# A change to a kernel

A Trainium2 kernel in Tile for eight cores. Each change is traced through the code before it is run; then its result is given, and at the end why.

## The inputs

From the reference program:

~~~python
kernel_name = 'mk_sandwich_d1_jaxref_r4_087db0'
_drawn_inputs = setup_float32
def setup_float32(seed: int=0):
    np.random.seed(seed)
    _w = jnp.asarray
    def _L0_attn_setup():
        import jax, jax.numpy as jnp
        import numpy as np
        N_EMBED = 512
        N_HEAD = 16
        HEAD_DIM = N_EMBED // N_HEAD
        def _rotate(x):
            x1, x2 = jnp.split(x, 2, axis=-1)
            return jnp.concatenate((-x2, x1), axis=-1)
        key = jax.random.key(0)
        k1, k2, k3 = jax.random.split(key, 3)
        B, T = (2, 512)
        x = jax.random.normal(k1, (B, T, N_EMBED), dtype=jnp.float32)
        w_attn = jax.random.normal(k2, ((N_HEAD + 2) * HEAD_DIM, N_EMBED), dtype=jnp.float32) * 0.02
        w_out = jax.random.normal(k3, (N_EMBED, N_EMBED), dtype=jnp.float32) * 0.02
        return {'x': x, 'w_attn': w_attn, 'w_out': w_out}
    _L0_attn_in = _L0_attn_setup()
    def _L0_ffn_setup():
        import jax, jax.numpy as jnp
        import numpy as np
        key = jax.random.key(0)
        k1, k2, k3, k4 = jax.random.split(key, 4)
        B, S, D_IN, D_OUT = (4, 1024, 512, 512)
        x = jax.random.normal(k1, (B, S, D_IN), dtype=jnp.float32)
        weight = jax.random.normal(k2, (D_OUT, D_IN), dtype=jnp.float32) * 0.02
        scale_weight = jax.random.uniform(k3, (D_OUT,), dtype=jnp.float32, minval=0.5, maxval=1.5)
        bias = jax.random.normal(k4, (D_OUT,), dtype=jnp.float32) * 0.02
        return {'x': x, 'weight': weight, 'scale_weight': scale_weight, 'bias': bias}
    _L0_ffn_in = _L0_ffn_setup()
    _d = {'L0_attn_x': _L0_attn_in['x'], 'L0_attn_w_attn': _L0_attn_in['w_attn'], 'L0_attn_w_out': _L0_attn_in['w_out'], 'L0_ffn_weight': _L0_ffn_in['weight'], 'L0_ffn_scale_weight': _L0_ffn_in['scale_weight'], 'L0_ffn_bias': _L0_ffn_in['bias']}
    _x0 = _d['L0_attn_x']
    _d['L0_attn_x'] = jax.random.normal(jax.random.fold_in(jax.random.key(0), 1), (1, 2048, 512), dtype=_x0.dtype)
    del _x0
    return _d
def setup_float32(seed=0):
    import zlib
    import numpy as np
    out = dict(_drawn_inputs(seed))
    spreads = {}
    factors = {}
    for name, (base, spread) in spreads.items():
        noise = np.random.default_rng([zlib.crc32(name.encode()), seed]).standard_normal(out[name].shape)
        drawn = base * np.exp(spread * noise) if base else spread * noise
        out[name] = jnp.asarray(drawn.astype(out[name].dtype))
    for name, factor in factors.items():
        out[name] = (out[name] * factor).astype(out[name].dtype)
    return out
def setup_inputs():
    return {k: jnp.asarray(v).astype(jnp.bfloat16) for k, v in setup_float32(0).items()}
~~~

## The kernel

This version passes the check below.

~~~python
import heapq
import numpy as np
import ml_dtypes
from concourse import mybir
import concourse.bass as bass
from concourse.libnrt import PhysicalAddress, get_dma_mask_from_physical, logical_to_physical_core_id
BF = mybir.dt.bfloat16
F32 = mybir.dt.float32
ACTF = mybir.ActivationFunctionType
ALU = mybir.AluOpType
ENG = mybir.EngineType
GROUPS = [list(range(8))]
PSUM = bass.MemoryType.PSUM
EPS = 1e-5
SCALE = 32.0 ** -0.5
CHUNKS = [(0, 0, 64), (0, 64, 64), (1, 0, 64), (1, 64, 32), (1, 96, 32)]
def input_shard_spec():
    return {"L0_attn_x": (None, ("core_a", "core_b", "hbm"), None)}
def _tables():
    d = 32
    pos = np.asarray(10000.0 ** ((-2.0 * np.arange(0, d, 2) - 1.0) / d), dtype=np.float32)
    ang = np.arange(2048, dtype=np.float32)[:, None] * pos[None, :]
    rot = np.concatenate((ang, ang), axis=-1)
    cos, sin = np.cos(rot), np.sin(rot)
    tab = np.stack([np.tile(cos.T, (4, 1)), np.tile(sin.T, (4, 1))])
    tab = tab.reshape(2, 128, 8, 2, 128).transpose(2, 1, 3, 0, 4).reshape(8, 128, 512)
    rm = np.zeros((128, 128), np.float32)
    for m in range(128):
        if m % 32 < 16:
            rm[m + 16, m] = -1.0
        else:
            rm[m - 16, m] = 1.0
    mats = np.concatenate([np.eye(128, dtype=np.float32), rm], axis=1)
    pair = []
    for nb in (2, 4):
        q = 128 // nb
        pair.append((np.arange(128)[:, None] % q == np.arange(128)[None, :] % q).astype(np.float32) / nb)
    return (tab.astype(ml_dtypes.bfloat16), mats.astype(ml_dtypes.bfloat16), np.concatenate(pair, axis=1))
def kernel(tc, ins, outs):
    nc = tc.nc
    x = ins["L0_attn_x"]
    wa = ins["L0_attn_w_attn"]
    wo = ins["L0_attn_w_out"]
    wf = ins["L0_ffn_weight"]
    sw = ins["L0_ffn_scale_weight"]
    bi = ins["L0_ffn_bias"]
    out = outs[0]
    tab_np, mats_np, pair_np = _tables()
    tab_d = nc.inline_tensor(tab_np, name="rope_tab")
    mats_d = nc.inline_tensor(mats_np, name="id_rot")
    pair_d = nc.inline_tensor(pair_np, name="pairs")
    with (
        tc.tile_pool(name="sb", bufs=1) as sb,
        tc.tile_pool(name="wk", bufs=2) as wk,
        tc.tile_pool(name="ps", bufs=1, space=PSUM) as ps,
    ):
        every = sb.tile([128, 8, 320], BF, name="every")
        rbs = [sb.tile([128, 8, 4 * qc], BF, name=f"rb{n}") for n, (_, _, qc) in enumerate(CHUNKS)]
        with tc.collective(
            replica_groups=GROUPS,
            shared_outs=[every[:]] + [rb[:] for rb in rbs],
            sems=1 + len(CHUNKS),
        ) as cc:
            with tc.manual_schedule(engines={ENG.PE, ENG.Activation, ENG.DVE, ENG.Pool, ENG.SP}):
                _body(tc, nc, sb, wk, ps, cc, every, rbs, x, wa, wo, wf, sw, bi, out, tab_d, mats_d, pair_d)
def _body(tc, nc, sb, wk, ps, cc, every, rbs, x, wa, wo, wf, sw, bi, out, tab_d, mats_d, pair_d):
    xr = x[0]
    mats = sb.tile([128, 256], BF, name="mats")
    ident, rotm = mats[:, 0:128], mats[:, 128:256]
    xs = [sb.tile([128, 512], BF, name=f"xs{t}") for t in range(2)]
    wkv = sb.tile([64, 512], BF, name="wkv")
    wq = [sb.tile([128, 512], BF, name=f"wq{g}") for g in range(4)]
    tab = sb.tile([128, 2, 2, 128], BF, name="tab")
    pairm = sb.tile([128, 256], F32, name="pairm")
    won = sb.tile([128, 4, 512], BF, name="won")
    wfn = sb.tile([128, 4, 512], BF, name="wfn")
    swt = sb.tile([128, 4], BF, name="swt")
    ball = sb.tile([128, 512], BF, name="ball")
    nc.scalar.dma_start(out=mats[:], in_=mats_d[:, :])
    nc.sync.dma_start(out=xs[0][:], in_=xr[0:128, :])
    nc.sync.dma_start(out=wkv[:], in_=wa[512:576, :])
    nc.sync.dma_start(out=xs[1][:], in_=xr[128:256, :])
    for g in range(4):
        nc.sync.dma_start(out=wq[g][:], in_=wa[g * 128:(g + 1) * 128, :])
    pid = nc.scalar.partition_id()
    nc.scalar.dma_start(out=tab[:].rearrange("p a b c -> p (a b c)"), in_=tab_d[bass.ds(pid, 1)].rearrange("o p f -> (o p) f"))
    nc.sync.dma_start(out=won[:], in_=wo.rearrange("(t p) i -> p t i", p=128))
    nc.sync.dma_start(out=wfn[:], in_=wf.rearrange("(t p) i -> p t i", p=128))
    nc.sync.dma_start(out=pairm[:], in_=pair_d[:, :])
    with nc.allow_non_contiguous_dma(reason="512 scale values, one per weight row"):
        nc.sync.dma_start(out=swt[:], in_=sw.rearrange("(t p) -> p t", p=128))
    nc.sync.dma_start(out=ball[:], in_=bi.rearrange("(o f) -> o f", o=1).to_broadcast([128, 512]))
    xes = {}
    for n, (t, qo, qc) in enumerate(CHUNKS):
        nb, W = 128 // qc, 4 * qc
        xe = sb.tile([128, W], BF, name=f"xe{n}")
        for cb in range(nb):
            nc.sync.dma_start(out=xe[cb * qc:(cb + 1) * qc, :], in_=xr[t * 128 + qo:t * 128 + qo + qc, cb * W:(cb + 1) * W])
        xes[n] = xe
    ones = sb.tile([128, 32], BF, name="ones")
    nc.vector.memset(ones[:], 1.0)
    zero = sb.tile([1, 512], BF, name="zero")
    nc.vector.memset(zero[:], 0.0)
    mask = sb.tile([128, 2], F32, name="mask")
    for i in range(4):
        nc.gpsimd.memset(mask[32 * i:32 * i + 32, 0:1], 1.0 - i % 2)
        nc.gpsimd.memset(mask[32 * i:32 * i + 32, 1:2], float(i % 2))
    kz = [sb.tile([128, 16, 128], BF, name=f"kz{pr}") for pr in range(2)]
    vs = sb.tile([128, 16, 32], BF, name="vs")
    vpid = nc.vector.partition_id()
    mhalf = sb.tile([128, 1], F32, name="mhalf")
    nc.vector.memset(mhalf[:], -0.5)
    warm = sb.tile([128, 8], F32, name="warm")
    nc.scalar.activation(warm[:], ones[:, 0:8], ACTF.Exp)
    def misc(shape, dt, name):
        return ps.tile(shape, dt, name=name, tag="misc", bufs=2)
    def rsqrt_of(v, name):
        r = wk.tile([128, 1], F32, name=name)
        nc.gpsimd.tensor_tensor(r[:], v, mhalf[:], ALU.pow)
        return r
    wqT = sb.tile([128, 4, 4, 128], BF, name="wqT")
    wkT = sb.tile([128, 4, 4, 32], BF, name="wkT")
    wvT = sb.tile([128, 4, 32], BF, name="wvT")
    xnT = sb.tile([128, 4, 256], BF, name="xnT")
    QT = sb.tile([128, 2, 4, 128], BF, name="QT")
    mine = sb.tile([128, 320], BF, name="mine")
    def ln_tile(t):
        st = wk.tile([128, 6], F32, name="st")
        nc.vector.bn_stats(st[:], xs[t][:])
        mv = wk.tile([128, 2], F32, name="xmv")
        nc.vector.bn_aggr(mv[:], st[:])
        ve = wk.tile([128, 1], F32, name="ve")
        nc.vector.tensor_scalar_add(ve[:], mv[:, 1:2], EPS)
        rs = rsqrt_of(ve[:], "rs")
        return mv, rs
    def xn_tile(t, mv, rs):
        xn = wk.tile([128, 512], BF, name="xn")
        nc.vector.tensor_scalar(xn[:], xs[t][:], mv[:, 0:1], rs[:, 0:1], ALU.subtract, ALU.mult)
        return xn
    def xT_tile(t, xn):
        px = misc([128, 4, 128], BF, "px")
        for c in range(4):
            nc.tensor.transpose(px[:, c, :], xn[:, c * 128:(c + 1) * 128], ident)
        nc.scalar.copy(xnT[:, 0:2, t * 128:(t + 1) * 128], px[:, 0:2])
        nc.vector.tensor_copy(xnT[:, 2:4, t * 128:(t + 1) * 128], px[:, 2:4])
    def xt(t, c):
        return xnT[:, c, t * 128:(t + 1) * 128]
    def wq_T(g, eng):
        pw = misc([128, 4, 128], BF, "pw")
        for c in range(4):
            nc.tensor.transpose(pw[:, c, :], wq[g][:, c * 128:(c + 1) * 128], ident)
        if eng:
            nc.vector.tensor_copy(wqT[:, g], pw[:])
        else:
            nc.scalar.copy(wqT[:, g], pw[:])
    def kv_mm(t):
        kv = ps.tile([128, 2, 512], F32, name="kv", tag="sc", bufs=2)
        for c in range(4):
            nc.tensor.matmul(kv[:, 0, 0:128], wkT[:, c].rearrange("p r d -> p (r d)"), xt(t, c), start=c == 0, stop=c == 3)
        for c in range(4):
            nc.tensor.matmul(kv[:, 1, 0:32], xt(t, c), wvT[:, c], start=c == 0, stop=c == 3)
        return kv
    def k_rope(t, kv):
        cos, sin = tab[:, t, 0, :], tab[:, t, 1, :]
        ka = wk.tile([128, 128], BF, name="ka")
        nc.vector.tensor_copy(ka[:], kv[:, 0, 0:128])
        nc.tensor.matmul(kv[:, 0, 256:384], rotm, ka[:], start=True, stop=True)
        nc.scalar.copy(mine[:, 256 + t * 32:288 + t * 32], kv[:, 1, 0:32])
        k1 = wk.tile([128, 128], BF, name="k1")
        k2 = wk.tile([128, 128], BF, name="k2")
        nc.vector.tensor_tensor(k1[:], ka[:], cos, ALU.mult)
        nc.vector.tensor_tensor(k2[:], kv[:, 0, 256:384], sin, ALU.mult)
        nc.vector.tensor_tensor(mine[:, t * 128:(t + 1) * 128], k1[:], k2[:], ALU.add)
    def q_mm(t):
        qp = ps.tile([128, 2, 512], F32, name="qp", tag="sc", bufs=2)
        for g in range(4):
            for c in range(4):
                nc.tensor.matmul(qp[:, 0, g * 128:(g + 1) * 128], wqT[:, g, c, :], xt(t, c), start=c == 0, stop=c == 3)
        return qp
    def q_rope(t, qp):
        qa = wk.tile([128, 4, 128], BF, name="qa")
        nc.scalar.copy(qa[:], qp[:, 0, :].rearrange("p (g q) -> p g q", g=4))
        nc.tensor.matmul(qp[:, 1, :], rotm, qa[:].rearrange("p g q -> p (g q)"), start=True, stop=True)
        q1 = wk.tile([128, 4, 128], BF, name="q1")
        q2 = wk.tile([128, 4, 128], BF, name="q2")
        cb = tab[:, t, 0, :].unsqueeze(1).to_broadcast([128, 4, 128])
        sbc = tab[:, t, 1, :].unsqueeze(1).to_broadcast([128, 4, 128])
        nc.vector.tensor_tensor(q1[:], qa[:], cb, ALU.mult)
        nc.vector.tensor_tensor(q2[:], qp[:, 1, :].rearrange("p (g q) -> p g q", g=4), sbc, ALU.mult)
        nc.vector.tensor_tensor(QT[:, t], q1[:], q2[:], ALU.add)
    l0 = ln_tile(0)
    pk = misc([128, 4, 64], BF, "pk")
    for c in range(4):
        nc.tensor.transpose(pk[:, c, :], wkv[:, c * 128:(c + 1) * 128], ident[0:64, 0:64])
    for rep in range(4):
        nc.scalar.copy(wkT[:, :, rep, :], pk[:, :, 0:32])
    l1 = ln_tile(1)
    xn0 = xn_tile(0, *l0)
    nc.vector.tensor_copy(wvT[:], pk[:, :, 32:64])
    xT_tile(0, xn0)
    xn1 = xn_tile(1, *l1)
    kv0 = kv_mm(0)
    xT_tile(1, xn1)
    k_rope(0, kv0)
    kv1 = kv_mm(1)
    wq_T(0, 0)
    k_rope(1, kv1)
    inc = cc.remote_dma_broadcast_einops(every[:], mine[:], remote_sem=cc.sems[0], repeat="R p f -> S p R f")
    cc.wait_inc(cc.sems[0], inc, acquire=[every[:]])
    wq_T(1, 1)
    wq_T(2, 0)
    wq_T(3, 1)
    qp0 = q_mm(0)
    q_rope(0, qp0)
    qp1 = q_mm(1)
    q_rope(1, qp1)
    def kT(kb, pr, ii):
        return kz[pr][64 * ii:64 * ii + 64, kb, :]
    def vv(kb):
        return vs[:, kb, :]
    def spread(j, src):
        kk = src[:, 0:256].rearrange("p (b k) -> p b k", b=2)
        for pr in range(2):
            nc.vector.tensor_scalar(kz[pr][:, 2 * j:2 * j + 2, :], kk, mask[:, pr:pr + 1], None, ALU.mult)
        nc.vector.tensor_copy(vs[:, 2 * j:2 * j + 2, :], src[:, 256:320].rearrange("p (b d) -> p b d", b=2))
    spread(0, mine)
    for j in range(1, 8):
        spread(j, every[:, bass.ds((vpid + j) & 7, 1), :].rearrange("p o f -> p (o f)"))
    woT = sb.tile([128, 4, 512], BF, name="woT")
    wfT = sb.tile([128, 4, 512], BF, name="wfT")
    bc = sb.tile([128, 512], F32, name="bc")
    preps = {}
    def prep_bias():
        st = wk.tile([128, 6], F32, name="wst")
        nc.vector.bn_stats(st[:], ball[:])
        mv = wk.tile([128, 2], F32, name="wmv")
        nc.vector.bn_aggr(mv[:], st[:])
        nc.vector.tensor_scalar(bc[:], ball[:], mv[:, 0:1], None, ALU.subtract)
        yield 1
    def prep_weights():
        for src, dst in ((won, woT), (wfn, wfT)):
            if src is wfn:
                for t in range(4):
                    nc.vector.tensor_scalar(wfn[:, t], wfn[:, t], swt[:, t:t + 1], None, ALU.mult)
            for c in range(4):
                pw = misc([128, 4, 128], BF, "pw2")
                for t in range(4):
                    nc.tensor.transpose(pw[:, t, :], src[:, t, c * 128:(c + 1) * 128], ident)
                flat = pw[:].rearrange("p t o -> p (t o)")
                st = wk.tile([128, 6], F32, name="wst")
                nc.vector.bn_stats(st[:], flat)
                mv = wk.tile([128, 2], F32, name="wmv")
                nc.vector.bn_aggr(mv[:], st[:])
                nc.vector.tensor_scalar(dst[:, c], flat, mv[:, 0:1], None, ALU.subtract)
                yield 2
    def pair(nb):
        return pairm[:, (nb // 2 - 1) * 128:(nb // 2) * 128]
    def prep_chunk(n):
        t, qo, qc = CHUNKS[n]
        nb, W = 128 // qc, 4 * qc
        xc0 = sb.tile([128, W], F32, name=f"xc0_{n}")
        mean = sb.tile([128, 1], F32, name=f"mean{n}")
        bl = sb.tile([128, W], F32, name=f"bl{n}")
        for cb in range(nb):
            p = slice(cb * qc, (cb + 1) * qc)
            nc.gpsimd.tensor_copy(bl[p, :], bc[p, cb * W:(cb + 1) * W])
        st = wk.tile([128, 6], F32, name="wst")
        nc.vector.bn_stats(st[:], xes[n][:])
        mv = wk.tile([128, 2], F32, name="wmv")
        nc.vector.bn_aggr(mv[:], st[:])
        yield 2
        pm = misc([128, 1], F32, "pm")
        nc.tensor.matmul(pm[:], pair(nb), mv[:, 0:1], start=True, stop=True)
        nc.vector.tensor_copy(mean[:], pm[:])
        nc.vector.tensor_scalar(xc0[:], xes[n][:], mean[:, 0:1], None, ALU.subtract)
        preps[n] = xc0, mean, bl
        yield 1
    def inv_rms(v, qc, name, psum=False, tail=False):
        nb, W = 128 // qc, 4 * qc
        acc = wk.tile([128, 1], F32, name="ssq")
        if psum and not tail:
            st = wk.tile([128, 6], F32, name="est")
            nc.vector.bn_stats(st[:], v)
            mv = wk.tile([128, 2], F32, name="emv")
            nc.vector.bn_aggr(mv[:], st[:])
            nc.vector.tensor_scalar(acc[:], mv[:, 0:1], mv[:, 0:1], mv[:, 1:2], ALU.mult, ALU.add)
        elif psum:
            jk = wk.tile([128, W], F32, name="jk")
            nc.scalar.activation(jk[:], v, ACTF.Square, scale=float(W) ** -0.5, accum_out=acc[:])
        else:
            jk = wk.tile([128, W], F32, name="jk")
            nc.vector.scalar_tensor_tensor(jk[:], v, 1.0 / W, v, ALU.mult, ALU.mult, accum_out=acc[:])
        pm = misc([128, 1], F32, "pm")
        return acc, pm, name
    def finish_rms(h, nb):
        acc, pm, name = h
        nc.tensor.matmul(pm[:], pair(nb), acc[:], start=True, stop=True)
        ve = wk.tile([128, 1], F32, name="eve")
        nc.vector.tensor_scalar_add(ve[:], pm[:], EPS)
        return rsqrt_of(ve[:], name)
    def epilogue(n, acc):
        t, qo, qc = CHUNKS[n]
        nb, W = 128 // qc, 4 * qc
        rc = wk.tile([128, W], F32, name="rc")
        nc.vector.reciprocal(rc[:], acc[:, 1, :])
        at = sb.tile([128, 4, qc], BF, name=f"at{n}")
        nc.vector.tensor_tensor(at[:].rearrange("p g q -> p (g q)"), acc[:, 0, :], rc[:], ALU.mult)
        yield 3
        xc0, mean, bl = preps[n]
        y = misc([128, W], F32, "y")
        for g in range(4):
            for cb in range(nb):
                p = slice(cb * qc, (cb + 1) * qc)
                nc.tensor.matmul(y[p, :], at[:, g, :], woT[:, g, cb * W:(cb + 1) * W], start=g == 0, stop=g == 3)
        h = inv_rms(y[:], qc, "r1", psum=True, tail=n == len(CHUNKS) - 1)
        yield 2
        r1 = finish_rms(h, nb)
        xc = wk.tile([128, W], BF, name="xc")
        nc.vector.scalar_tensor_tensor(xc[:], y[:], r1[:, 0:1], xc0[:], ALU.mult, ALU.add)
        h = inv_rms(xc[:], qc, "r2")
        yield 3
        J = W // 128
        pt = misc([128, J, 128], BF, "pxt")
        for j in range(J):
            nc.tensor.transpose(pt[:, j, :], xc[:, j * 128:(j + 1) * 128], ident)
        xcT = wk.tile([128, J, 128], BF, name="xcT")
        nc.vector.tensor_copy(xcT[:], pt[:])
        yield 1
        r2 = finish_rms(h, nb)
        x1 = wk.tile([128, W], F32, name="x1")
        nc.vector.tensor_scalar(x1[:], xc[:], mean[:, 0:1], None, ALU.add)
        z = misc([128, W], F32, "z")
        for c in range(4):
            ci, j = divmod(c, J)
            for cb in range(nb):
                p = slice(cb * qc, (cb + 1) * qc)
                nc.tensor.matmul(z[p, :], xcT[:, j, ci * qc:(ci + 1) * qc], wfT[:, c, cb * W:(cb + 1) * W], start=c == 0, stop=c == 3)
        zt = wk.tile([128, W], F32, name="zt")
        nc.vector.scalar_tensor_tensor(zt[:], z[:], r2[:, 0:1], bl[:], ALU.mult, ALU.add)
        h = inv_rms(zt[:], qc, "r3")
        yield 3
        r3 = finish_rms(h, nb)
        ot = sb.tile([128, W], BF, name=f"ot{n}")
        nc.vector.scalar_tensor_tensor(ot[:], zt[:], r3[:, 0:1], x1[:], ALU.mult, ALU.add)
        send(n, ot)
    def send(n, ot):
        t, qo, qc = CHUNKS[n]
        nb, W = 128 // qc, 4 * qc
        rb = rbs[n]
        sem = cc.sems[1 + n]
        orow = out[0].rearrange("(r q) d -> q r d", r=8)
        q0 = t * 128 + qo
        for arm in tc.SwitchCoreId([ENG.Pool, ENG.SP], n=128):
            r = arm.logical % 8
            root = logical_to_physical_core_id(arm.logical - r, arm.node_id_4)
            if r:
                pa = PhysicalAddress.from_phys(root, node_id=arm.node_id_4)
                cc.remote_dma(
                    rb[:, r, :], ot[:], remote_sem=sem, pid=pa.pnc, routing_id=pa.rid,
                    dma_engine_mask=get_dma_mask_from_physical(arm.pa.phys, root),
                )
            else:
                cc.wait_entry_barrier(synchronizes=[rb[:]])
                tot = 0
                for rr in range(1, 8):
                    src = logical_to_physical_core_id(arm.logical + rr, arm.node_id_4)
                    tot += bin(get_dma_mask_from_physical(src, root)).count("1")
                for cb in range(nb):
                    p = slice(cb * qc, (cb + 1) * qc)
                    cs = slice(cb * W, (cb + 1) * W)
                    nc.sync.dma_start(out=orow[q0:q0 + qc, 0, cs], in_=ot[p, :])
                cc.wait_inc(sem, tot, acquire=[rb[:]])
                for cb in range(nb):
                    p = slice(cb * qc, (cb + 1) * qc)
                    cs = slice(cb * W, (cb + 1) * W)
                    nc.sync.dma_start(out=orow[q0:q0 + qc, 1:8, cs], in_=rb[p, 1:8, :])
    stream = []
    for n, (t, qo, qc) in enumerate(CHUNKS):
        nk = 128 // qc
        for kg in range(16 // nk):
            for pr in range(2):
                stream.append((n, kg, pr, kg == 16 // nk - 1 and pr == 1))
    accs = {}
    def scores(k):
        n, kg, pr, _ = stream[k]
        t, qo, qc = CHUNKS[n]
        N, nk = 4 * qc, 128 // qc
        s = ps.tile([128, 2, 512], F32, name="s", tag="sc", bufs=2)
        for kk in range(nk):
            for ii in range(2):
                nc.tensor.matmul(
                    s[:, ii, kk * N:(kk + 1) * N],
                    kT(kg * nk + kk, pr, ii),
                    QT[64 * ii:64 * ii + 64, t, :, qo:qo + qc],
                    start=True, stop=True,
                )
        return s
    def gather(n, k, pt, which):
        _, kg, pr, _ = stream[k]
        qc = CHUNKS[n][2]
        N, nk = 4 * qc, 128 // qc
        for kk in range(nk):
            for ii in range(2):
                i = pr + 2 * ii
                kb = kg * nk + kk
                yield (accs[n][32 * i:32 * i + 32, which, :], ones[:] if which else vv(kb), pt[:, ii, kk * N:(kk + 1) * N], i)
    def accumulate(*lists):
        lists = [list(v) for v in lists]
        for j in range(max(len(v) for v in lists)):
            for v in lists:
                for dst, w, p, i in v[j // 2 * 2:j // 2 * 2 + 2] if j % 2 == 0 else ():
                    nc.tensor.matmul(dst, w, p, start=False, stop=False, tile_position=(0, 32 * i))
    heap = []
    seq = [0]
    def run_bg(k):
        while heap and heap[0][0] <= k:
            due, _, g = heapq.heappop(heap)
            d = next(g, None)
            if d is not None:
                seq[0] += 1
                heapq.heappush(heap, (max(due, k) + d, seq[0], g))
    def start_bg(k, g):
        seq[0] += 1
        heapq.heappush(heap, (k, seq[0], g))
    start_bg(1, prep_weights())
    start_bg(2, prep_bias())
    u0 = 0
    for n, (t, qo, qc) in enumerate(CHUNKS):
        start_bg(max(u0 - 4, 4), prep_chunk(n))
        u0 += qc // 4
    U = len(stream)
    held = None
    sq = {0: scores(0)}
    for k in range(U):
        n, kg, pr, last = stream[k]
        if k == 0:
            sq[1] = scores(1)
        s = sq.pop(k)
        pt = wk.tile([128, 2, 512], BF, name="pt", bufs=4)
        nc.scalar.activation(pt[:], s[:], ACTF.Exp, scale=SCALE)
        if k + 2 < U:
            sq[k + 2] = scores(k + 2)
        if n not in accs:
            accs[n] = ps.tile([128, 2, 4 * CHUNKS[n][2]], F32, name="acc", tag="acc", bufs=2)
            nc.tensor.matmul(accs[n][:].rearrange("p a f -> p (a f)"), zero[:, 0:128], zero[:, 0:8 * CHUNKS[n][2]], start=True, stop=False)
        if held is not None:
            accumulate(gather(n, k, pt, 0), gather(*held, 1))
        else:
            accumulate(gather(n, k, pt, 0))
        held = (n, k, pt)
        if last:
            accumulate(gather(*held, 1))
            held = None
            nc.tensor.matmul(accs[n][:].rearrange("p a f -> p (a f)"), zero[:, 0:128], zero[:, 0:8 * CHUNKS[n][2]], start=False, stop=True)
            g = epilogue(n, accs[n])
            d = next(g)
            seq[0] += 1
            heapq.heappush(heap, (k + d, seq[0], g))
        run_bg(k)
    while heap:
        run_bg(heap[0][0])
~~~

## The check

Each version is built for the chip and then run in the instruction-level simulator with its race detector on. The run must end, and the outputs must be finite and agree with the reference within bounds. A version can fail by a data race, a semaphore race, a deadlock, NaN or inf, wrong values, a read of memory that it has not written, or a refusal by the build. The simulator fills memory that was never written with NaN and refuses most reads of bytes that still belong to an earlier tile. Tile gives a tile its slot at its first write; tiles of one tag take their slots in the order in which the code first writes them, while other ready work may be reordered; a deadlock over slots is found when the kernel is built. The race detector takes semaphore waits and drains, with what follows from them, as order. Queue order serves between TensorE's matmuls and transposes, except in the row-tile case below; on another engine it does not order a compute instruction's write after an earlier compute instruction's read, whatever the distance. It also counts as data races, when nothing orders them, two engines on one PSUM bank and 32-partition quadrant, reads included; two matmuls from different row tiles of one tiling mode into one bank and quadrant; and two Pool instructions in which different Q7 cores both read or both write the same 16 partitions, the cores being counted from each operand's start partition. A wait on an engine's compute instruction covers its earlier compute instructions. Most reads of SBUF or PSUM bytes last written under another tensor's name are refused, padding included.

## Change 1, to the kernel above

~~~diff
--- before.py
+++ after.py
@@ -14,6 +14,8 @@
 EPS = 1e-5
 SCALE = 32.0 ** -0.5
 CHUNKS = [(0, 0, 64), (0, 64, 64), (1, 0, 64), (1, 64, 32), (1, 96, 32)]
+GROUPS_Q = [(0, 0, 128), (1, 0, 64), (1, 64, 32), (1, 96, 32)]
+GROUP_OF = [0, 0, 1, 2, 3]
 def input_shard_spec():
     return {"L0_attn_x": (None, ("core_a", "core_b", "hbm"), None)}
 def _tables():
@@ -55,11 +57,11 @@
         tc.tile_pool(name="ps", bufs=1, space=PSUM) as ps,
     ):
         every = sb.tile([128, 8, 320], BF, name="every")
-        rbs = [sb.tile([128, 8, 4 * qc], BF, name=f"rb{n}") for n, (_, _, qc) in enumerate(CHUNKS)]
+        rbs = [sb.tile([128, 8, 4 * qc], BF, name=f"rb{n}") for n, (_, _, qc) in enumerate(GROUPS_Q)]
         with tc.collective(
             replica_groups=GROUPS,
             shared_outs=[every[:]] + [rb[:] for rb in rbs],
-            sems=1 + len(CHUNKS),
+            sems=1 + len(GROUPS_Q),
         ) as cc:
             with tc.manual_schedule(engines={ENG.PE, ENG.Activation, ENG.DVE, ENG.Pool, ENG.SP}):
                 _body(tc, nc, sb, wk, ps, cc, every, rbs, x, wa, wo, wf, sw, bi, out, tab_d, mats_d, pair_d)
@@ -76,14 +78,29 @@
     wfn = sb.tile([128, 4, 512], BF, name="wfn")
     swt = sb.tile([128, 4], BF, name="swt")
     ball = sb.tile([128, 512], BF, name="ball")
+    ones = sb.tile([128, 32], BF, name="ones")
+    nc.vector.memset(ones[:], 1.0)
+    warm = sb.tile([128, 8], F32, name="warm")
+    nc.scalar.activation(warm[:], ones[:, 0:8], ACTF.Exp)
+    zero = sb.tile([128, 512], BF, name="zero")
+    nc.gpsimd.memset(zero[:], 0.0)
+    mhalf = sb.tile([128, 1], F32, name="mhalf")
+    nc.vector.memset(mhalf[:], -0.5)
+    mask = sb.tile([128, 2], F32, name="mask")
+    for i in range(4):
+        nc.vector.memset(mask[32 * i:32 * i + 32, 0:1], 1.0 - i % 2)
+        nc.vector.memset(mask[32 * i:32 * i + 32, 1:2], float(i % 2))
+    kz = [sb.tile([128, 16, 128], BF, name=f"kz{pr}") for pr in range(2)]
+    vs = sb.tile([128, 16, 32], BF, name="vs")
+    nc.sync.dma_start(out=xs[0][:], in_=xr[0:128, :])
     nc.scalar.dma_start(out=mats[:], in_=mats_d[:, :])
-    nc.sync.dma_start(out=xs[0][:], in_=xr[0:128, :])
     nc.sync.dma_start(out=wkv[:], in_=wa[512:576, :])
     nc.sync.dma_start(out=xs[1][:], in_=xr[128:256, :])
     for g in range(4):
         nc.sync.dma_start(out=wq[g][:], in_=wa[g * 128:(g + 1) * 128, :])
-    pid = nc.scalar.partition_id()
-    nc.scalar.dma_start(out=tab[:].rearrange("p a b c -> p (a b c)"), in_=tab_d[bass.ds(pid, 1)].rearrange("o p f -> (o p) f"))
+    pid = nc.gpsimd.partition_id()
+    nc.gpsimd.dma_start(out=tab[:].rearrange("p a b c -> p (a b c)"), in_=tab_d[bass.ds(pid, 1)].rearrange("o p f -> (o p) f"))
+    vpid = nc.vector.partition_id()
     nc.sync.dma_start(out=won[:], in_=wo.rearrange("(t p) i -> p t i", p=128))
     nc.sync.dma_start(out=wfn[:], in_=wf.rearrange("(t p) i -> p t i", p=128))
     nc.sync.dma_start(out=pairm[:], in_=pair_d[:, :])
@@ -91,27 +108,15 @@
         nc.sync.dma_start(out=swt[:], in_=sw.rearrange("(t p) -> p t", p=128))
     nc.sync.dma_start(out=ball[:], in_=bi.rearrange("(o f) -> o f", o=1).to_broadcast([128, 512]))
     xes = {}
-    for n, (t, qo, qc) in enumerate(CHUNKS):
+    for n, (t, qo, qc) in enumerate(GROUPS_Q):
         nb, W = 128 // qc, 4 * qc
+        if nb == 1:
+            xes[n] = xs[t]
+            continue
         xe = sb.tile([128, W], BF, name=f"xe{n}")
         for cb in range(nb):
             nc.sync.dma_start(out=xe[cb * qc:(cb + 1) * qc, :], in_=xr[t * 128 + qo:t * 128 + qo + qc, cb * W:(cb + 1) * W])
         xes[n] = xe
-    ones = sb.tile([128, 32], BF, name="ones")
-    nc.vector.memset(ones[:], 1.0)
-    zero = sb.tile([1, 512], BF, name="zero")
-    nc.vector.memset(zero[:], 0.0)
-    mask = sb.tile([128, 2], F32, name="mask")
-    for i in range(4):
-        nc.gpsimd.memset(mask[32 * i:32 * i + 32, 0:1], 1.0 - i % 2)
-        nc.gpsimd.memset(mask[32 * i:32 * i + 32, 1:2], float(i % 2))
-    kz = [sb.tile([128, 16, 128], BF, name=f"kz{pr}") for pr in range(2)]
-    vs = sb.tile([128, 16, 32], BF, name="vs")
-    vpid = nc.vector.partition_id()
-    mhalf = sb.tile([128, 1], F32, name="mhalf")
-    nc.vector.memset(mhalf[:], -0.5)
-    warm = sb.tile([128, 8], F32, name="warm")
-    nc.scalar.activation(warm[:], ones[:, 0:8], ACTF.Exp)
     def misc(shape, dt, name):
         return ps.tile(shape, dt, name=name, tag="misc", bufs=2)
     def rsqrt_of(v, name):
@@ -127,7 +132,7 @@
     def ln_tile(t):
         st = wk.tile([128, 6], F32, name="st")
         nc.vector.bn_stats(st[:], xs[t][:])
-        mv = wk.tile([128, 2], F32, name="xmv")
+        mv = sb.tile([128, 2], F32, name=f"xmv{t}")
         nc.vector.bn_aggr(mv[:], st[:])
         ve = wk.tile([128, 1], F32, name="ve")
         nc.vector.tensor_scalar_add(ve[:], mv[:, 1:2], EPS)
@@ -137,6 +142,10 @@
         xn = wk.tile([128, 512], BF, name="xn")
         nc.vector.tensor_scalar(xn[:], xs[t][:], mv[:, 0:1], rs[:, 0:1], ALU.subtract, ALU.mult)
         return xn
+    def spin(m, n=512):
+        w = misc([128, 512], F32, "spin")
+        for _ in range(m):
+            nc.tensor.matmul(w[:, 0:n], zero[:, 0:128], zero[:, 0:n], start=True, stop=True)
     def xT_tile(t, xn):
         px = misc([128, 4, 128], BF, "px")
         for c in range(4):
@@ -153,67 +162,90 @@
             nc.vector.tensor_copy(wqT[:, g], pw[:])
         else:
             nc.scalar.copy(wqT[:, g], pw[:])
-    def kv_mm(t):
+    def k_mm(t):
         kv = ps.tile([128, 2, 512], F32, name="kv", tag="sc", bufs=2)
         for c in range(4):
             nc.tensor.matmul(kv[:, 0, 0:128], wkT[:, c].rearrange("p r d -> p (r d)"), xt(t, c), start=c == 0, stop=c == 3)
+        return kv
+    def v_mm(t, kv):
         for c in range(4):
             nc.tensor.matmul(kv[:, 1, 0:32], xt(t, c), wvT[:, c], start=c == 0, stop=c == 3)
-        return kv
-    def k_rope(t, kv):
-        cos, sin = tab[:, t, 0, :], tab[:, t, 1, :]
+    def k_copy(kv):
         ka = wk.tile([128, 128], BF, name="ka")
-        nc.vector.tensor_copy(ka[:], kv[:, 0, 0:128])
+        nc.scalar.copy(ka[:], kv[:, 0, 0:128])
+        return ka
+    def k_rot(t, kv, ka):
         nc.tensor.matmul(kv[:, 0, 256:384], rotm, ka[:], start=True, stop=True)
         nc.scalar.copy(mine[:, 256 + t * 32:288 + t * 32], kv[:, 1, 0:32])
+        cos, sin = tab[:, t, 0, :], tab[:, t, 1, :]
         k1 = wk.tile([128, 128], BF, name="k1")
         k2 = wk.tile([128, 128], BF, name="k2")
         nc.vector.tensor_tensor(k1[:], ka[:], cos, ALU.mult)
         nc.vector.tensor_tensor(k2[:], kv[:, 0, 256:384], sin, ALU.mult)
         nc.vector.tensor_tensor(mine[:, t * 128:(t + 1) * 128], k1[:], k2[:], ALU.add)
-    def q_mm(t):
-        qp = ps.tile([128, 2, 512], F32, name="qp", tag="sc", bufs=2)
-        for g in range(4):
+    def q_mm(t, qp, gs):
+        for g in gs:
             for c in range(4):
-                nc.tensor.matmul(qp[:, 0, g * 128:(g + 1) * 128], wqT[:, g, c, :], xt(t, c), start=c == 0, stop=c == 3)
-        return qp
-    def q_rope(t, qp):
+                nc.tensor.matmul(qp[:, g * 128:(g + 1) * 128], wqT[:, g, c, :], xt(t, c), start=c == 0, stop=c == 3)
+    def q_copy(t, qp, on_act):
         qa = wk.tile([128, 4, 128], BF, name="qa")
-        nc.scalar.copy(qa[:], qp[:, 0, :].rearrange("p (g q) -> p g q", g=4))
-        nc.tensor.matmul(qp[:, 1, :], rotm, qa[:].rearrange("p g q -> p (g q)"), start=True, stop=True)
+        if on_act:
+            nc.scalar.copy(qa[:], qp.rearrange("p (g q) -> p g q", g=4))
+        else:
+            nc.vector.tensor_copy(qa[:], qp.rearrange("p (g q) -> p g q", g=4))
+        return qa
+    def q_rot(t, qr, qa):
+        nc.tensor.matmul(qr, rotm, qa[:].rearrange("p g q -> p (g q)"), start=True, stop=True)
         q1 = wk.tile([128, 4, 128], BF, name="q1")
         q2 = wk.tile([128, 4, 128], BF, name="q2")
         cb = tab[:, t, 0, :].unsqueeze(1).to_broadcast([128, 4, 128])
         sbc = tab[:, t, 1, :].unsqueeze(1).to_broadcast([128, 4, 128])
         nc.vector.tensor_tensor(q1[:], qa[:], cb, ALU.mult)
-        nc.vector.tensor_tensor(q2[:], qp[:, 1, :].rearrange("p (g q) -> p g q", g=4), sbc, ALU.mult)
+        nc.vector.tensor_tensor(q2[:], qr.rearrange("p (g q) -> p g q", g=4), sbc, ALU.mult)
         nc.vector.tensor_tensor(QT[:, t], q1[:], q2[:], ALU.add)
+    spin(6)
     l0 = ln_tile(0)
     pk = misc([128, 4, 64], BF, "pk")
     for c in range(4):
         nc.tensor.transpose(pk[:, c, :], wkv[:, c * 128:(c + 1) * 128], ident[0:64, 0:64])
     for rep in range(4):
         nc.scalar.copy(wkT[:, :, rep, :], pk[:, :, 0:32])
+    nc.scalar.copy(wvT[:], pk[:, :, 32:64])
+    wq_T(0, 0)
+    xn0 = xn_tile(0, *l0)
     l1 = ln_tile(1)
-    xn0 = xn_tile(0, *l0)
-    nc.vector.tensor_copy(wvT[:], pk[:, :, 32:64])
     xT_tile(0, xn0)
+    wq_T(1, 0)
+    kv0 = k_mm(0)
+    v_mm(0, kv0)
+    ka0 = k_copy(kv0)
     xn1 = xn_tile(1, *l1)
-    kv0 = kv_mm(0)
     xT_tile(1, xn1)
-    k_rope(0, kv0)
-    kv1 = kv_mm(1)
-    wq_T(0, 0)
-    k_rope(1, kv1)
+    qp0 = ps.tile([128, 2, 512], F32, name="qp", tag="acc", bufs=1)
+    q_mm(0, qp0[:, 0], (0,))
+    k_rot(0, kv0, ka0)
+    kv1 = k_mm(1)
+    v_mm(1, kv1)
+    ka1 = k_copy(kv1)
+    wq_T(2, 1)
+    q_mm(0, qp0[:, 0], (1,))
+    k_rot(1, kv1, ka1)
     inc = cc.remote_dma_broadcast_einops(every[:], mine[:], remote_sem=cc.sems[0], repeat="R p f -> S p R f")
     cc.wait_inc(cc.sems[0], inc, acquire=[every[:]])
-    wq_T(1, 1)
-    wq_T(2, 0)
-    wq_T(3, 1)
-    qp0 = q_mm(0)
-    q_rope(0, qp0)
-    qp1 = q_mm(1)
-    q_rope(1, qp1)
+    wq_T(3, 0)
+    q_mm(0, qp0[:, 0], (2, 3))
+    qa0 = q_copy(0, qp0[:, 0], True)
+    q_rot(0, qp0[:, 1], qa0)
+    def q_tile1():
+        qp = misc([128, 512], F32, "qp1")
+        for g in range(4):
+            q_mm(1, qp[:], (g,))
+            if g % 2:
+                yield 1
+        qa = q_copy(1, qp[:], False)
+        yield 2
+        qr = misc([128, 512], F32, "qr1")
+        q_rot(1, qr[:], qa)
     def kT(kb, pr, ii):
         return kz[pr][64 * ii:64 * ii + 64, kb, :]
     def vv(kb):
@@ -224,8 +256,11 @@
             nc.vector.tensor_scalar(kz[pr][:, 2 * j:2 * j + 2, :], kk, mask[:, pr:pr + 1], None, ALU.mult)
         nc.vector.tensor_copy(vs[:, 2 * j:2 * j + 2, :], src[:, 256:320].rearrange("p (b d) -> p b d", b=2))
     spread(0, mine)
-    for j in range(1, 8):
-        spread(j, every[:, bass.ds((vpid + j) & 7, 1), :].rearrange("p o f -> p (o f)"))
+    def spread_rest():
+        for j in range(1, 8):
+            spread(j, every[:, bass.ds((vpid + j) & 7, 1), :].rearrange("p o f -> p (o f)"))
+            if j > 1:
+                yield 3
     woT = sb.tile([128, 4, 512], BF, name="woT")
     wfT = sb.tile([128, 4, 512], BF, name="wfT")
     bc = sb.tile([128, 512], F32, name="bc")
@@ -241,7 +276,7 @@
         for src, dst in ((won, woT), (wfn, wfT)):
             if src is wfn:
                 for t in range(4):
-                    nc.vector.tensor_scalar(wfn[:, t], wfn[:, t], swt[:, t:t + 1], None, ALU.mult)
+                    nc.gpsimd.tensor_scalar(wfn[:, t], wfn[:, t], swt[:, t:t + 1], None, ALU.mult)
             for c in range(4):
                 pw = misc([128, 4, 128], BF, "pw2")
                 for t in range(4):
@@ -252,13 +287,18 @@
                 mv = wk.tile([128, 2], F32, name="wmv")
                 nc.vector.bn_aggr(mv[:], st[:])
                 nc.vector.tensor_scalar(dst[:, c], flat, mv[:, 0:1], None, ALU.subtract)
-                yield 2
+                yield 3
     def pair(nb):
         return pairm[:, (nb // 2 - 1) * 128:(nb // 2) * 128]
-    def prep_chunk(n):
-        t, qo, qc = CHUNKS[n]
+    def prep_group(n):
+        t, qo, qc = GROUPS_Q[n]
         nb, W = 128 // qc, 4 * qc
         xc0 = sb.tile([128, W], F32, name=f"xc0_{n}")
+        if nb == 1:
+            mean = l0[0] if t == 0 else l1[0]
+            nc.vector.tensor_scalar(xc0[:], xes[n][:], mean[:, 0:1], None, ALU.subtract)
+            preps[n] = xc0, mean, bc
+            return
         mean = sb.tile([128, 1], F32, name=f"mean{n}")
         bl = sb.tile([128, W], F32, name=f"bl{n}")
         for cb in range(nb):
@@ -274,7 +314,6 @@
         nc.vector.tensor_copy(mean[:], pm[:])
         nc.vector.tensor_scalar(xc0[:], xes[n][:], mean[:, 0:1], None, ALU.subtract)
         preps[n] = xc0, mean, bl
-        yield 1
     def inv_rms(v, qc, name, psum=False, tail=False):
         nb, W = 128 // qc, 4 * qc
         acc = wk.tile([128, 1], F32, name="ssq")
@@ -290,29 +329,43 @@
         else:
             jk = wk.tile([128, W], F32, name="jk")
             nc.vector.scalar_tensor_tensor(jk[:], v, 1.0 / W, v, ALU.mult, ALU.mult, accum_out=acc[:])
-        pm = misc([128, 1], F32, "pm")
-        return acc, pm, name
+        return acc, name
     def finish_rms(h, nb):
-        acc, pm, name = h
-        nc.tensor.matmul(pm[:], pair(nb), acc[:], start=True, stop=True)
+        acc, name = h
+        src = acc
+        if nb > 1:
+            src = misc([128, 1], F32, "pm")
+            nc.tensor.matmul(src[:], pair(nb), acc[:], start=True, stop=True)
         ve = wk.tile([128, 1], F32, name="eve")
-        nc.vector.tensor_scalar_add(ve[:], pm[:], EPS)
+        nc.vector.tensor_scalar_add(ve[:], src[:], EPS)
         return rsqrt_of(ve[:], name)
-    def epilogue(n, acc):
-        t, qo, qc = CHUNKS[n]
+    ats = {}
+    def normalize(c):
+        t, qo, qc = CHUNKS[c]
+        n = GROUP_OF[c]
+        gq = GROUPS_Q[n]
+        N = 4 * qc
+        if n not in ats:
+            ats[n] = sb.tile([128, 4, gq[2]], BF, name=f"at{n}")
+        h = slice(256 * (c % 2), 256 * (c % 2) + N)
+        rc = wk.tile([128, N], F32, name="rc")
+        nc.vector.reciprocal(rc[:], smb[:, h])
+        o = qo - gq[1]
+        nc.vector.tensor_tensor(
+            ats[n][:, :, o:o + qc], pvb[:, h].rearrange("p (g q) -> p g q", g=4),
+            rc[:].rearrange("p (g q) -> p g q", g=4), ALU.mult,
+        )
+    def epilogue(n):
+        t, qo, qc = GROUPS_Q[n]
         nb, W = 128 // qc, 4 * qc
-        rc = wk.tile([128, W], F32, name="rc")
-        nc.vector.reciprocal(rc[:], acc[:, 1, :])
-        at = sb.tile([128, 4, qc], BF, name=f"at{n}")
-        nc.vector.tensor_tensor(at[:].rearrange("p g q -> p (g q)"), acc[:, 0, :], rc[:], ALU.mult)
-        yield 3
+        at = ats[n]
         xc0, mean, bl = preps[n]
         y = misc([128, W], F32, "y")
         for g in range(4):
             for cb in range(nb):
                 p = slice(cb * qc, (cb + 1) * qc)
                 nc.tensor.matmul(y[p, :], at[:, g, :], woT[:, g, cb * W:(cb + 1) * W], start=g == 0, stop=g == 3)
-        h = inv_rms(y[:], qc, "r1", psum=True, tail=n == len(CHUNKS) - 1)
+        h = inv_rms(y[:], qc, "r1", psum=True, tail=n == len(GROUPS_Q) - 1)
         yield 2
         r1 = finish_rms(h, nb)
         xc = wk.tile([128, W], BF, name="xc")
@@ -344,7 +397,7 @@
         nc.vector.scalar_tensor_tensor(ot[:], zt[:], r3[:, 0:1], x1[:], ALU.mult, ALU.add)
         send(n, ot)
     def send(n, ot):
-        t, qo, qc = CHUNKS[n]
+        t, qo, qc = GROUPS_Q[n]
         nb, W = 128 // qc, 4 * qc
         rb = rbs[n]
         sem = cc.sems[1 + n]
@@ -380,7 +433,6 @@
         for kg in range(16 // nk):
             for pr in range(2):
                 stream.append((n, kg, pr, kg == 16 // nk - 1 and pr == 1))
-    accs = {}
     def scores(k):
         n, kg, pr, _ = stream[k]
         t, qo, qc = CHUNKS[n]
@@ -403,13 +455,19 @@
             for ii in range(2):
                 i = pr + 2 * ii
                 kb = kg * nk + kk
-                yield (accs[n][32 * i:32 * i + 32, which, :], ones[:] if which else vv(kb), pt[:, ii, kk * N:(kk + 1) * N], i)
+                acc = smb if which else pvb
+                h = slice(256 * (n % 2), 256 * (n % 2) + N)
+                yield (acc[32 * i:32 * i + 32, h], ones[:] if which else vv(kb), pt[:, ii, kk * N:(kk + 1) * N], i, kb)
     def accumulate(*lists):
         lists = [list(v) for v in lists]
         for j in range(max(len(v) for v in lists)):
             for v in lists:
-                for dst, w, p, i in v[j // 2 * 2:j // 2 * 2 + 2] if j % 2 == 0 else ():
-                    nc.tensor.matmul(dst, w, p, start=False, stop=False, tile_position=(0, 32 * i))
+                for dst, w, p, i, kb in v[j // 2 * 2:j // 2 * 2 + 2] if j % 2 == 0 else ():
+                    nc.tensor.matmul(dst, w, p, start=kb == 0, stop=kb == 15, tile_position=(0, 32 * i))
+    def finish(c, k):
+        normalize(c)
+        if c + 1 == len(CHUNKS) or GROUP_OF[c + 1] != GROUP_OF[c]:
+            start_bg(k + 2, epilogue(GROUP_OF[c]))
     heap = []
     seq = [0]
     def run_bg(k):
@@ -422,40 +480,34 @@
     def start_bg(k, g):
         seq[0] += 1
         heapq.heappush(heap, (k, seq[0], g))
-    start_bg(1, prep_weights())
-    start_bg(2, prep_bias())
-    u0 = 0
-    for n, (t, qo, qc) in enumerate(CHUNKS):
-        start_bg(max(u0 - 4, 4), prep_chunk(n))
-        u0 += qc // 4
+    acc = ps.tile([128, 2, 512], F32, name="acc", tag="acc", bufs=1)
+    pvb, smb = acc[:, 0], acc[:, 1]
+    sr = spread_rest()
+    next(sr)
+    start_bg(0, sr)
+    start_bg(1, q_tile1())
+    start_bg(6, prep_weights())
+    start_bg(8, prep_bias())
+    start_bg(20, prep_group(0))
+    start_bg(24, prep_group(1))
+    start_bg(40, prep_group(2))
+    start_bg(44, prep_group(3))
     U = len(stream)
     held = None
-    sq = {0: scores(0)}
+    sq = {0: scores(0), 1: scores(1)}
     for k in range(U):
         n, kg, pr, last = stream[k]
-        if k == 0:
-            sq[1] = scores(1)
         s = sq.pop(k)
         pt = wk.tile([128, 2, 512], BF, name="pt", bufs=4)
         nc.scalar.activation(pt[:], s[:], ACTF.Exp, scale=SCALE)
         if k + 2 < U:
             sq[k + 2] = scores(k + 2)
-        if n not in accs:
-            accs[n] = ps.tile([128, 2, 4 * CHUNKS[n][2]], F32, name="acc", tag="acc", bufs=2)
-            nc.tensor.matmul(accs[n][:].rearrange("p a f -> p (a f)"), zero[:, 0:128], zero[:, 0:8 * CHUNKS[n][2]], start=True, stop=False)
-        if held is not None:
-            accumulate(gather(n, k, pt, 0), gather(*held, 1))
-        else:
-            accumulate(gather(n, k, pt, 0))
+        accumulate(gather(n, k, pt, 0), gather(*held, 1) if held else ())
+        if held and held[0] != n:
+            finish(held[0], k)
         held = (n, k, pt)
-        if last:
-            accumulate(gather(*held, 1))
-            held = None
-            nc.tensor.matmul(accs[n][:].rearrange("p a f -> p (a f)"), zero[:, 0:128], zero[:, 0:8 * CHUNKS[n][2]], start=False, stop=True)
-            g = epilogue(n, accs[n])
-            d = next(g)
-            seq[0] += 1
-            heapq.heappush(heap, (k + d, seq[0], g))
         run_bg(k)
+    accumulate(gather(*held, 1))
+    finish(held[0], U)
     while heap:
         run_bg(heap[0][0])
~~~

### Trace

1. The diff, in order.
 - `GROUPS_Q` and `GROUP_OF` are added: four output groups (128, 64, 32, 32 queries) over five chunks. `rbs` and the semaphore count follow the four groups.
 - `ones`, `warm`, `zero` (now 128 partitions), `mhalf`, `mask`, `kz` and `vs` move up. The `zero` memset goes to Pool, the mask memsets to DVE, and the `tab` load to Pool's queue.
 - `xes[0]` becomes `xs[0]`; `xmv{t}` moves to `sb`.
 - `spin` writes a `misc` PSUM tile. K and Q projection are split up; `qp0` uses tag `acc`, and tile 1's queries become the generator `q_tile1`.
 - `spread` for j=1..7 becomes the generator `spread_rest`.
 - The `wfn` scaling goes to Pool, and `prep_weights` yields 3.
 - `prep_group`, `finish_rms`, `normalize` and `epilogue` are per group.
 - One two-bank `acc` tile replaces the per-chunk accumulators; start and stop come from `kb`.
 - The main loop is reordered, and the background start times are new.

2. PSUM space. Tag `sc` has 2 slots of [128,2,512] F32, two banks each: 4 banks. Tag `misc` has 2 one-bank slots: 2 banks. Tag `acc` has bufs=1 at two banks. The total is 8 banks, which fits. `qp0` is last read by the `q2` product in `q_rot(0, ...)`, before the first `accumulate` writes `acc`, so the single slot passes on in code order.

3. Zero regions. Can a `start=kb == 0` wipe a live group? The Trainium skill's PSUM page says the bits are cleared per bank and per written quadrant. Quadrant i = pr + 2*ii receives kb 0 to 15 in order, one group per quadrant and chunk. At k=16, chunk 1 starts in `pvb` columns 256:512, when chunk 0's `pvb` groups have ended at k=15. The `smb` part of chunk 0 ends in that same step, in the other bank, and chunk 1's sums begin at k=17. Only bits are cleared, so chunk 0's data remain for `normalize`. For qc=32, nk=4 and kb runs 4*kg+kk, also once through 0..15. No clash. The DVE reads of this bank are ordered against the TensorE writes by Tile's bank tracking within one tensor.

4. `misc` order in the preamble. The tiles are `spin`, `pk`, `pw`(0), `px`(0), `pw`(1), `px`(1), `pw`(2), `pw`(3). `pk`'s last reader, the `wvT` copy, is issued before `px`(0) takes its slot. Each later tile is evacuated by copies placed directly after its transposes. No slot is needed before its holder's readers have been issued.

5. Stream numbering. For qc=64, nk=2, so kg runs over 8 values with two `pr` each: unit k of chunk 0 has kg = k//2 and pr = k%2. Chunk 0 is k=0..15, chunk 1 is 16..31, chunk 2 is 32..47, chunk 3 is 48..55, chunk 4 is 56..63. `scores` reads `kT(kg * nk + kk, pr, ii)`, which is `kz[pr]` blocks 2*(k//2) and 2*(k//2)+1. `spread(j, ...)` writes `kz[pr][:, 2 * j:2 * j + 2, :]`. Unit k of chunk 0 therefore needs `spread` number j = k//2.

6. When does each `spread` run? `spread(0, mine)` is direct. `next(sr)` runs j=1, which does not yield because of `if j > 1`, and then j=2, which yields. `start_bg(0, sr)` makes the generator due at 0, and each resumption adds 3 by `max(due, k) + d`:
 - run_bg(0): j=3
 - run_bg(3): j=4
 - run_bg(6): j=5
 - run_bg(9): j=6
 - run_bg(12): j=7

7. When are the blocks read? Units 0 and 1 are issued before the loop; step k issues `sq[k + 2] = scores(k + 2)`. `run_bg(k)` is the last line of the step, after that. The first unit needing j is 2j, issued in step 2j-2, so j must have run in a step below 2j-2.
 - j=3: read at step 4, written at 0. Good.
 - j=4: read at 6, written at 3. Good.
 - j=5: read at 8, written at 6. Good.
 - j=6: read at 10, written at 9. Good.
 - j=7: read at step 12 by `scores(14)`, written in `run_bg(12)`, later in the same step.

8. Is there another writer of blocks 14 and 15? `kz` has no memset; its only writes are the `tensor_scalar` pair in `spread`, and only j=7 covers columns 14:16. `stream[14]` is (0, 7, 0, False), so `scores(14)` reads `kz[0][64 * ii:64 * ii + 64, 14, :]` and block 15. Can the heap advance j=7? A generator is resumed only once its due time is at most k; after j=6 at k=9 it is due at 12, and the other starts (1, 6, 8) do not change that. Tile tracks dependencies in the order traced, so the matmuls carry no dependency on a later write; the later write instead waits for the read. The read thus precedes the only write of those bytes, on every core. `kz` lies in `sb` with bufs=1, and the bytes were never written.

9. Does `vs` have the same problem? `vv(14)` is first used at step 14 by `gather(n, 14, pt, 0)`, after step 12's write. That read is good. `scores(15)`, issued at step 13 and reading `kz[1]`, is also after it. Only unit 14 is affected.

10. `q_tile1`: due 1 (g 0,1), 2 (g 2,3), 3 (copy), 5 (rotation). `qp1` holds one `misc` slot over steps 1 to 3, and `prep_weights` starts at 6. `QT[:, 1]` is first read by `scores(32)`, issued at step 30. No fault.

11. Preparation and epilogues. `prep_weights` runs at 6, 9, ..., 27; `prep_bias` at 8. `prep_group(0)` at 20 uses `bc`, already traced. Chunk 1 finishes at k=32, so `epilogue(0)` starts at 34, after `woT` and `wfT` are complete. `y` lives from 34 to 36. Group 1 runs at 50, 52, 55, 56 and 59; group 2's `y` from 58 to 60 leaves a second `misc` slot for group 1's `pm` at 59. No slot cycle.

12. Operands and engines. `mean` for group 0 is `xmv0`, now in `sb`, so it survives. The Pool `tensor_scalar` on `wfn` touches SBUF only. `spin` reads `zero` after its memset. `normalize` gives each DVE instruction a single PSUM tensor input. The semaphore count is 1 + 4, and `send` uses `cc.sems[1 + n]` for n=0..3. Nothing is refused here.

13. Weighing. The one fault found is certain on every schedule and is met at unit 14: a matmul reads `kz[0]` blocks 14 and 15 before `spread(7, ...)` has written them. The simulator holds NaN there, so NaN would follow into the scores, but the cause and first event is the read of unwritten memory. The forecast is a failure by that read.

Verdict before the run: it reads memory that it has not written, or goes out of bounds (chance of passing: 4 in 100).

### Result

The version read memory that it had not written, or went out of bounds.

~~~text
concourse.bass_interp.WorkerFailure: Worker process crashed during simulation: 1 (exit code 1), 2 (exit code 1), 3 (exit code 1), 4 (exit code 1), 5 (exit code 1), 6 (exit code 1), 7 (exit code 1), 8 (exit code 1)
Worker 1 raised RuntimeError: Attempt to read data for sbuf tensor kz0_144 (id: 30) accessed memory that's uninitialized
(The other workers' errors are in this exception's `raised`, and on stderr.)
~~~

## Trying a fix

Step 7 of the trace, with step 8, found this fault. The message's tensor `kz0_144` is `kz[0]`, read by `scores(14)` in step 12 before `spread(7, ...)` writes blocks 14 and 15. `yield 3` in `spread_rest` sets that lag; a stride of 2 matches the consumption.

~~~diff
--- before.py
+++ after.py
@@ -261,5 +261,5 @@
             spread(j, every[:, bass.ds((vpid + j) & 7, 1), :].rearrange("p o f -> p (o f)"))
             if j > 1:
-                yield 3
+                yield 2
     woT = sb.tile([128, 4, 512], BF, name="woT")
     wfT = sb.tile([128, 4, 512], BF, name="wfT")
~~~

With `yield 2`, j=3 to 7 are written in steps 0, 2, 4, 6 and 8 and first read in steps 4, 6, 8, 10 and 12, so no unit leads its writer. No tile or PSUM slot is added. The remaining risk is a fault hidden so far, chiefly the Pool copies of `bc` in `prep_group(1)` and `prep_group(2)`, which count their cores from different start partitions. A pass is likelier than not. Chance of passing: 77 in 100.

The patched version passed the check.

The pass confirms that with `yield 2` all five resumed blocks are written before their first read, and that nothing later fails this check, the Pool copies of `bc` included; the patched version was not run on a chip. The patch cures the fault. It gives up part of the spacing: j=7 moves from step 12 to step 8. A second `next(sr)` before the loop would also serve: j=7 would then run at step 9.

## Why change 1 failed

The rule comes from the code and the message: a matmul may read only bytes of `kz` already written, and dependencies follow the order in which the code issues instructions. A later write cannot supply an earlier read.

Before the change, `for j in range(1, 8)` ran in full before any score, so every block had its writer first.

A chip would be harmed: it would multiply whatever SBUF held there.

The trace in hindsight. The forecast was right, and by the right cause. Steps 5 to 8 decided it, and step 9's limit to unit 14 holds. One statement is false: step 1 lists `normalize` as per group, but `finish` calls `normalize(c)` once per chunk, and it fills that chunk's part of the group's `ats[n]`; the forecast does not rest on it. The failing run stopped at the unwritten read and tested nothing later. The patched version ran on through the halves of `acc` for chunks 0 and 1 and the epilogue slots, whose lines the patch leaves alone, and passed, as steps 3 and 11 expected.

To carry over. When straight-line writes become a generator resumed every few steps, tabulate for each block the step that writes it and the step that issues its first read, counting the prefetch distance and whether the resumption stands above or below the prefetch in the loop body. Recount when the chunk size changes the blocks used per step.
